# A change to a kernel

A Trainium2 kernel in raw Bass. Each change is traced through the code before it is run; then its result is given, and at the end why.

## The inputs

From the reference program:

~~~python
kernel_name = 'mk_xattn_ffn_d2_seqx_r4_8f49d8'
~~~

The reference program's inputs, by name, type and shape:

~~~text
x: float32 [8, 256, 256]
ctx_768: float32 [8, 256, 192]
mask_BxS_bf1: bool [8, 256]
mask_BxS2_bf1: bool [8, 256]
L0_xattn_Wq: float32 [256, 128]
L0_xattn_Wk: float32 [192, 128]
L0_xattn_Wv: float32 [192, 256]
L0_xattn_W_film_in: float32 [256, 512]
L0_xattn_b_film_in: float32 [512]
L0_xattn_W_film_out: float32 [256, 512]
L0_xattn_b_film_out: float32 [512]
L0_xattn_g_norm_in: float32 [256]
L0_xattn_b_norm_in: float32 [256]
L0_xattn_g_norm_out: float32 [256]
L0_xattn_b_norm_out: float32 [256]
L0_xattn_g_ffn: float32 [256]
L0_xattn_b_ffn: float32 [256]
L0_xattn_W1: float32 [256, 1024]
L0_xattn_b1: float32 [1024]
L0_xattn_W2: float32 [1024, 256]
L0_xattn_b2: float32 [256]
L0_xattn_log_dt: float32 [256]
L0_xattn_A_re: float32 [256, 64]
L0_xattn_A_im: float32 [256, 64]
L0_xattn_C_re: float32 [256, 64]
L0_xattn_C_im: float32 [256, 64]
L0_xattn_D_skip: float32 [256]
L0_xattn_mod_gate: float32 []
L0_ffn_q_nw: float32 [255, 256]
L0_ffn_q_nb: float32 [255]
L0_ffn_q_w1: float32 [256, 256, 16]
L0_ffn_q_b1: float32 [256, 16]
L0_ffn_q_w2: float32 [256, 16, 256]
L0_ffn_q_b2: float32 [256, 256]
L0_ffn_k_nw: float32 [255, 256]
L0_ffn_k_nb: float32 [255]
L0_ffn_k_w1: float32 [256, 256, 16]
L0_ffn_k_b1: float32 [256, 16]
L0_ffn_k_w2: float32 [256, 16, 256]
L0_ffn_k_b2: float32 [256, 256]
L0_ffn_v_nw: float32 [255, 256]
L0_ffn_v_nb: float32 [255]
L0_ffn_v_w1: float32 [256, 256, 16]
L0_ffn_v_b1: float32 [256, 16]
L0_ffn_v_w2: float32 [256, 16, 256]
L0_ffn_v_b2: float32 [256, 256]
L0_ffn_f_nw: float32 [255, 256]
L0_ffn_f_nb: float32 [255]
L0_ffn_f_w1: float32 [256, 256, 16]
L0_ffn_f_b1: float32 [256, 16]
L0_ffn_f_w2: float32 [256, 16, 256]
L0_ffn_f_b2: float32 [256, 256]
L1_xattn_wq: float32 [256, 256]
L1_xattn_bq: float32 [256]
L1_xattn_wk: float32 [192, 256]
L1_xattn_bk: float32 [256]
L1_xattn_wv: float32 [192, 256]
L1_xattn_bv: float32 [256]
L1_xattn_wo: float32 [256, 256]
L1_xattn_bo: float32 [256]
L1_ffn_router_w: float32 [256, 8]
L1_ffn_router_bias: float32 []
L1_ffn_gate_w: float32 [8, 256, 128]
L1_ffn_up_w: float32 [8, 256, 128]
L1_ffn_down_w: float32 [8, 128, 256]
L1_ffn_s_gate_w: float32 [256, 512]
L1_ffn_s_up_w: float32 [256, 512]
L1_ffn_s_down_w: float32 [512, 256]
~~~

## The kernel

This version passes the check below. Parts that the changes do not touch are left out, as marked.

~~~python
from contextlib import ExitStack
import numpy as np
import concourse.bass as bass
from concourse import mybir
ALU = mybir.AluOpType
ACT = mybir.ActivationFunctionType
AX_X = mybir.AxisListType.X
F32 = mybir.dt.float32
BF16 = mybir.dt.bfloat16
I32 = mybir.dt.int32
U8 = mybir.dt.uint8
P = 128
B = 8
S = 256
D = 256
DCTX = 192
CP = DCTX // 2
ST = S // P
DC = D // P
# ... lines 20 to 25 left out
NEG_MASK = -1e30
NEG_TAKEN = -3e38
EPS = 1e-5
NN, NL, LW, DEPTH = 255, 256, 16, 8
H1, DH1 = 16, 16
NE, EI, TOPE = 8, 128, 4
# ... lines 32 to 42 left out
GH = GL * LW
# ... lines 44 to 50 left out
def reached(eng, signal, i, k=None):
    eng.wait_ge(signal.s, i * signal.per + (signal.per if k is None else k))
# ... lines 53 to 73 left out
        self.eng, self.s, self.base, self.per, self.n = eng, handle, turn * per, per, 0
# ... lines 75 to 78 left out
    def wait(self, n=None):
# ... lines 80 to 89 left out
        self.nc, self.ctx, self.dram, self.own = nc, ctx, dram, []
        self.x = self.sb(ctx, "x_tokens", [P, NT, D])
        self.ctxT = self.sb(ctx, "ctx_T", [CP, 2, B * S])
# ... lines 93 to 104 left out
    def sb(self, ctx, name, shape, dt=F32, side="left"):
        return ctx.enter_context(self.nc.sbuf_tensor(name, shape, dt, side=side))
# ... lines 107 to 130 left out
        self.own = []
# ... lines 132 to 141 left out
PARTS = 2 * 32 + 1
BIAS = 5 * D
class FirstWeights:
    LOADS, LATE = 16, 6
    def __init__(self, core, ctx):
        self.dram = core.dram
        def sb(name, shape, dt=F32):
            return core.sb(ctx, "a_" + name, shape, dt)
        wq = sb("wq", [P, DC, P])
        wk = sb("wk", [CP, 2, P])
        wv = sb("wv", [CP, 2, D])
        film = [sb("film_in", [P, DC, 2 * D]), sb("film_out", [P, DC, 2 * D])]
        bias = sb("biases", [PARTS, BIAS])
# ... lines 155 to 165 left out
        self.loaded, self.late = core.lasting_sem("a_loaded"), core.lasting_sem("a_late_loaded")
    def load(self, sp):
        (wq, wk, wv, film, bias, gate, g_in, b_in, g_out, b_out, g_ffn, b_ffn, w1, b1, w2, dft,
         idft, vmask8, tmask8) = self.buffers
        def load(out, in_, signal=self.loaded):
            sp.dma_start(out, in_).then_inc(signal, 16)
        def split(name, p=P):
            return self.dram["L0_xattn_" + name].rearrange("(c p) n -> p c n", p=p)
        def spread(name, n=P):
            return self.dram["L0_xattn_" + name].partition_broadcast(n)
        load(wq[:], split("Wq"))
        load(wk[:], split("Wk", CP))
        load(wv[:], split("Wv", CP))
        load(vmask8[:], self.dram["mask_BxS2_bf1"].rearrange("b s -> (b s)")
             .partition_broadcast(P))
        load(tmask8[:], self.dram["mask_BxS_bf1"])
        load(gate[:], spread("mod_gate"))
        for n, name in enumerate(("b_film_in", "b_film_out")):
            load(bias[:, 2 * D * n:2 * D * (n + 1)], spread(name, PARTS))
        load(bias[:, 4 * D:], spread("b2", PARTS))
        for t, name in ((g_in, "g_norm_in"), (b_in, "b_norm_in"), (g_out, "g_norm_out"),
                        (b_out, "b_norm_out")):
            load(t[:], spread(name))
        for t, name in ((g_ffn, "g_ffn"), (b_ffn, "b_ffn"), (b1, "b1")):
            load(t[:], self.dram["L0_xattn_" + name])
        for n, name in enumerate(("W_film_in", "W_film_out")):
            load(film[n][:], split(name), self.late)
        load(dft[:], self.dram["dft"], self.late)
        load(idft[:], self.dram["idft"], self.late)
        load(w1[:], split("W1"), self.late)
        load(w2[:], split("W2"), self.late)
def first_stage(core, ctx, kr, ki, weights, leaves, tokens):
    nc, dram = core.nc, core.dram
    R = H0 * ST
    HALF = R // 2
    HD = D // 2
    with ExitStack() as own:
        def sb(name, shape, dt=F32):
            return core.sb(own, name, shape, dt)
# ... lines 205 to 208 left out
        loaded, late = weights.loaded, weights.late
        N_LOADS, N_LATE = weights.LOADS, weights.LATE
# ... lines 211 to 233 left out
        neg_mask, half = sb("a_neg_mask", [P, 1]), sb("a_minus_half", [P, ST])
# ... lines 235 to 242 left out
        xnT, qk, score = sb("a_xnT", [P, DC, S]), sb("a_qk", [P, 2, S]), sb("a_score", [P, R, S])
        top = sb("a_top", [P, R, TOPK])
# ... lines 245 to 260 left out
        xT_ps, xT_sb = sig("a_xT_ps"), sig("a_xT_sb")
        proj_ps, proj_sb = sig("a_proj_ps"), sig("a_proj_sb")
        v_ps, v_sb = sig("a_v_ps"), sig("a_v_sb")
# ... lines 264 to 267 left out
        at_ps, at_sb = sig("a_attnT_ps"), sig("a_attnT_sb")
# ... lines 269 to 276 left out
        o_var, o_rs, o_sb, done = sig("a_o_var"), sig("a_o_rstd"), sig("a_o"), sig("a_done")
# ... lines 278 to 281 left out
        scale = float(DH0) ** -0.5
# ... lines 283 to 867 left out
                def values(f, g):
                    at = f * S + g * P
                    for c in range(2):
                        last = pe.matmul(pB[:, g, :], core.ctxT[:, c, at:at + P], wv[:, c, :],
                                         start=(c == 0), stop=(c == 1))
                    return last
# ... lines 874 to 1083 left out
    def __init__(self, core, ctx, name, kinds, tiles=ST, lasting=False):
        self.core, self.kinds, self.tiles = core, kinds, tiles
# ... lines 1086 to 1088 left out
        self.half = core.sb(ctx, name + "_minus_half", [P, tiles])
# ... lines 1090 to 1110 left out
GROUP = 8
# ... lines 1112 to 1114 left out
WORD = 23
WORDS = 2
assert UNITS - 1 <= WORD * WORDS
EXPONENT, FRACTION_BITS = 127, 23
XW = D + 4
# ... lines 1120 to 1158 left out
        do(pool.affine_select(out=self.tri[:], in_=self.tri[:], compare_op=ALU.is_gt, fill=0.0,
                              base=0, pattern=[[1, P]], channel_multiplier=-1))
# ... lines 1161 to 1165 left out
        do(pool.affine_select(out=here, in_=here, compare_op=ALU.is_ge, fill=0.0, base=0,
                              pattern=[[-WORD, WORDS]], channel_multiplier=1))
        do(pool.affine_select(out=here, in_=here, compare_op=ALU.is_ge, fill=0.0, base=WORD - 1,
                              pattern=[[WORD, WORDS]], channel_multiplier=-1))
        n = 0
        for width, step, base, by_row in ((2, P, 0, 1), (4, NL, 0, 0), (NT, P, 0, 1),
                                          (NG8, 1, 0, 0), (NG8, P, 0, 1)):
# ... lines 1173 to 1196 left out
        self.rows = core.dram["group_w"]
# ... lines 1198 to 1202 left out
        at = (f * PAIRS8 + pair) * P
        rows = self.rows[at:at + P]
# ... lines 1205 to 1218 left out
        self.earlier = core.sb(ctx, f"earlier_groups{nf}", [P, nf, NT + 1, NG8], BF16)
# ... lines 1220 to 1223 left out
        self.core, self.tokens, self.leaves = core, tokens, leaves
        self.places, self.rows, self.nw, self.xnT = places, rows, nw, xnT
        def sb(n, shape, dt=F32):
            return core.sb(ctx, "r_" + n, shape, dt)
# ... lines 1228 to 1236 left out
        self.loaded = [core.sem(f"r_loaded{f}") for f in range(self.NF)]
# ... lines 1238 to 1246 left out
        dram = self.core.dram
# ... lines 1248 to 1320 left out
        groups, earlier = self.places.groups, self.places.earlier
        dve.wait_ge(self.G_ps, n + 1)
        at = slice(b * ST, (b + 1) * ST)
# ... lines 1324 to 1376 left out
        self.core, self.leaf_i, self.weights = core, leaf_i, weights
# ... lines 1378 to 1392 left out
        self.core = core
        self.space = core.sb(ctx, "rows_ahead", [P, NT * D])
        self.rows = self.space[:].rearrange("p (b n t d) -> p b n t d", b=self.BATCHES, n=2, t=ST)
# ... lines 1396 to 1410 left out
def group_products(core, name, first, nf, leaves, weights, places, rows, beside, gelu=False,
                   tokens=None, ahead=None):
# ... lines 1413 to 1416 left out
        def sb(n, shape, dt=F32):
            return core.sb(own, f"{name}_{n}", shape, dt)
# ... lines 1419 to 1438 left out
        at = sb("at", [P, NT, NG8])
# ... lines 1440 to 1443 left out
        psY = [core.ps(own, f"{name}_psY{n}", [P, 512]) for n in range(3)]
# ... lines 1445 to 1979 left out
def token_attention(core, leaves, weights, places, rows, leaf_i, ahead):
    nc, dram = core.nc, core.dram
    MASKED, SLOTS4 = 127, 4
    with ExitStack() as own:
        def sb(n, shape, dt=F32):
            return core.sb(own, "t_" + n, shape, dt)
# ... lines 1986 to 1996 left out
        psO, psY = core.ps(own, "t_psO", [P, ST, D]), core.ps(own, "t_psY", [P, DC, S])
        psL, psF = core.ps(own, "t_psL", [P, 2, S]), core.ps(own, "t_psF", [P, 2, S])
        psG = core.ps(own, "t_psG", [P, ST, NG8 + 1])
        loaded, ready = core.sem("t_loaded"), core.sem("t_ready")
# ... lines 2001 to 2019 left out
        with nc.Block() as block:
# ... lines 2021 to 2067 left out
                def weigh(b):
                    act.wait_ge(max_sb, b + 1)
                    for t in range(ST):
                        last = act.activation(p[:, t, :], psS[:, t, :], ACT.Exp,
                                              bias=nmx[:, t:t + 1], scale=float(D) ** -0.5,
                                              accum_out=total[b % 2][:, t:t + 1])
                    last.then_inc(p_sb, 1)
# ... lines 2075 to 2097 left out
            def _(dve):
                def maximum(b):
                    do = Chain(dve, mchain, b, 1)
                    dve.wait_ge(s_ps, b + 1)
                    if b:
                        dve.wait_ge(p_sb, b)
                    do(dve.tensor_reduce(mx[:], psS[:], AX_X, ALU.max))
                    dve.tensor_scalar(nmx[:], mx[:], -float(D) ** -0.5, None, ALU.mult
                                      ).then_inc(max_sb, 1)
                    do.end()
# ... lines 2108 to 2128 left out
                def sides(b):
                    dve.wait_ge(l_ps, b + 1)
                    if b:
                        dve.wait_ge(f_ps, b)
# ... lines 2133 to 2136 left out
                def take(b):
# ... lines 2138 to 2143 left out
                    dve.tensor_copy(rows[:, at, leaf_at(3)], psG[:, :, NG8]).then_inc(g_sb, 1)
# ... lines 2145 to 2151 left out
                dve.memset(places.earlier[:, 0, 0, :], 0.0).then_inc(ready, 1)
                dve.wait_ge(loaded, 16 * 3)
                for c, k in enumerate((P, MASKED)):
                    dve.tensor_scalar(nb[0:k, c:c + 1], nb[0:k, c:c + 1], -1.0, None, ALU.mult
                                      ).then_inc(ready, 1)
                dve.wait_ge(ready, 3)
# ... lines 2158 to 2171 left out
            def _(pe):
# ... lines 2173 to 2196 left out
                def values(b):
                    pe.wait_ge(pT_sb, b + 1)
                    landed(pe, b, 2)
                    if b:
                        pe.wait_ge(y_sb, b)
                    for t in range(ST):
                        for c in range(ST):
                            last = pe.matmul(psO[:, t, :], pT[:, c, t * P:(t + 1) * P],
                                             qkv[b % SLOTS4][:, 2, c, :], start=(c == 0),
                                             stop=(c == ST - 1))
                    last.then_inc(o_ps, 1)
                def turn_y(b):
# ... lines 2209 to 2211 left out
                    transposes(psY, lambda t: rows[:, b * ST + t, 0:D]).then_inc(yT_ps, 1)
# ... lines 2213 to 2221 left out
                def follow(b):
# ... lines 2223 to 2229 left out
                    last.then_inc(f_ps, 1)
# ... lines 2231 to 2239 left out
                for k in range(B + 3):
                    a, b, c, d = k, k - 1, k - 2, k - 3
                    if c == 0:
                        pe.wait_ge(loaded, 16 * 3)
# ... lines 2244 to 2261 left out
QC = H1 // 4
HALVES = 2
SUM_ROW = DH1
def past(eng, signal, count):
# ... lines 2266 to 2280 stand in the diff
        wq, wk, wv, wo, bq, bk, bv, bo = self.buffers
# ... lines 2282 to 2296 stand in the diff
    QK_SLOTS = 3
    with ExitStack() as own:
# ... lines 2299 to 2304 stand in the diff
        v = [sb(f"v{n}", [P, ST, H1, 32]) for n in range(2)]
        top = sb("max", [P, QC, ST, P])
        probT = [sb(f"probT{c}", [P, 4, ST, S]) for c in range(QC)]
        attT = sb("attT", [P, QC, S])
        total = sb("total", [P, HALVES, ST, H1 // 2])
        att, attnT = sb("att", [P, ST, D]), sb("attnT", [P, DC, S])
        norms = Norms(core, own, "c", 1)
        psA = core.ps(own, "c_psA", [P, 4, ST, S])
        psY = [core.ps(own, f"c_psY{n}", [P, 2, S]) for n in range(4)]
        ready, blank = core.sem("c_ready"), core.sem("c_blank")
        ahead_ps, ahead_sb = core.sem("c_first_chunk_ps"), core.sem("c_first_chunk_sb")
        x_in = [core.sem(f"c_x_in{b}") for b in range(B)]
        sig = core.flag
        bias_in, norm, done = (sig("c_" + n) for n in ("bias_in", "norm", "done"))
        raw = [sb(f"raw{n}", [P, 2, ST, S]) for n in range(2)]
        xT_ps, xT_sb, v_ps, v_sb, at_ps, at_sb, f_ps = (
            sig("c_" + n) for n in ("xT_ps", "xT_sb", "v_ps", "v_sb", "at_ps", "at_sb", "f_ps"))
        q_ps, q_sb, k_ps, k_sb, m_ps, m_sb, o_ps, o_sb, t_ps, t_sb = (
            sig("c_" + n, HALVES) for n in ("q_ps", "q_sb", "k_ps", "k_sb", "max_ps", "max_sb",
                                            "o_ps", "o_sb", "t_ps", "t_sb"))
        scores, halved, copied, maxes = (sig("c_" + n, QC) for n in (
# ... lines 2326 to 2336 stand in the diff
                ahead.load(sp)
            @block.gpsimd
            def _(pool):
# ... lines 2340 to 2353 left out
                def front_bias(b):
                    reached(pool, norm, b)
                    pool.tensor_tensor(tiles(b), tiles(b),
                                       bo[:].unsqueeze(1).to_broadcast([P, ST, D]),
                                       ALU.add).then_inc(bias_in.s, 1)
# ... lines 2359 to 2373 stand in the diff
                for b in range(2, B):
                    front(b)
# ... lines 2376 to 2378 left out
                moe_front.root(pool, 0)
            @block.scalar
# ... lines 2381 to 2393 stand in the diff
                    if c >= 2:
                        reached(act, maxes, b, c - 1)
                    elif b:
                        reached(act, maxes, b - 1, c + 3)
                    act.activation(raw[c % 2][:], psA[:, 2:4], ACT.Copy).then_inc(copied.s, 1)
                def weigh(b, c):
                    reached(act, keyed, b, c + 1)
                    act.activation(probT[c][:], psA[:], ACT.Exp, scale=float(DH1) ** -0.5
# ... lines 2402 to 2418 stand in the diff
                queries(0, 0)
                queries(0, 1)
                for b in range(B + 2):
# ... lines 2422 to 2429 stand in the diff
                        weigh(p, 2)
# ... lines 2431 to 2453 stand in the diff
            def _(dve):
                def rows_of(b):
# ... lines 2456 to 2470 left out
                        reached(dve, xT_ps, b - 1)
                    norms.normal(dve, b, 0, xn, rows_of(b)).then_inc(norm.s, 1)
# ... lines 2473 to 2489 stand in the diff
                    dve.tensor_reduce(out[:, 2:4], raw[c % 2][:], AX_X, ALU.max
                                      ).then_inc(maxes.s, 1)
# ... lines 2492 to 2503 stand in the diff
                        o[:, :, :, 0:DH1],
                        total[:, n].unsqueeze(3).to_broadcast([P, ST, H1 // 2, DH1]),
                        ALU.mult).then_inc(t_sb.s, 1)
                    do.end()
                def finish(b):
# ... lines 2509 to 2515 stand in the diff
                dve.wait_ge(blank, 3)
                for t in v:
                    dve.memset(t[:, :, :, SUM_ROW:SUM_ROW + 1], 1.0).then_inc(blank, 1)
# ... lines 2519 to 2521 left out
                dve.wait_ge(loaded, 16 * N_LOADS)
                dve.wait_ge(ready, READY)
# ... lines 2524 to 2526 left out
                for b in range(B + 2):
                    pp, p, n = b - 2, b - 1, b + 1
                    if b == B:
# ... lines 2530 to 2613 stand in the diff
                def score_product(b, c):
                    q, k = qT[b % QK_SLOTS], kT[b % QK_SLOTS]
                    reached(pe, q_sb, b, c // 2 + 1)
                    reached(pe, k_sb, b, c // 2 + 1)
                    if c == 3:
                        reached(pe, exps, b, 1)
                    elif b:
                        reached(pe, exps, b - 1, c + 2)
                    elif c:
# ... lines 2623 to 2645 stand in the diff
                    q, k = qT[b % QK_SLOTS], kT[b % QK_SLOTS]
                    reached(pe, m_sb, b, c // 2 + 1)
                    if c < 2:
                        scores_read(b, c + 3)
                    elif b + 1 < B:
                        scores_read(b + 1, c - 1)
                    else:
# ... lines 2653 to 2659 stand in the diff
                def value_sums(b, n):
# ... lines 2661 to 2690 stand in the diff
                def shares_turned(b):
# ... lines 2692 to 2725 stand in the diff
                x_turned(0)
                query_product(0, 0)
                query_product(0, 1)
                for b in range(B + 2):
# ... lines 2730 to 2778 stand in the diff
NU = NH + NE
class MoeWeights:
    LOADS = 13
    def __init__(self, core, ctx):
        self.dram = core.dram
        def sb(n, shape, dt=F32):
            return core.sb(ctx, "m_" + n, shape, dt)
# ... lines 2786 to 2788 left out
        bias = sb("router_bias", [P, 1])
        lower = sb("lower", [P, NE, NE])
        self.buffers = gate, up, down, router, bias, lower
        self.loaded = core.lasting_sem("m_loaded")
    def load(self, sp):
        gate, up, down, router, bias, lower = self.buffers
        def load(out, in_):
            sp.dma_start(out, in_).then_inc(self.loaded, 16)
        def split(name):
            return self.dram["L1_ffn_" + name].rearrange("(c p) n -> p c n", p=P)
        load(router[:], split("router_w"))
        load(bias[:], self.dram["L1_ffn_router_bias"].partition_broadcast(P))
        load(lower[:].rearrange("p a b -> p (a b)"), self.dram["lower"].partition_broadcast(P))
        for t, name in ((gate, "gate_w"), (up, "up_w")):
            for c in range(DC):
                load(t[:, NH:NU, c, :], self.dram["L1_ffn_" + name][:, c * P:(c + 1) * P, :]
                     .rearrange("e p n -> p e n"))
                load(t[:, 0:NH, c, :], self.dram["L1_ffn_s_" + name][c * P:(c + 1) * P, :]
                     .rearrange("p (u n) -> p u n", n=P))
        load(down[:, NH:NU, :], self.dram["L1_ffn_down_w"].rearrange("e p n -> p e n"))
        load(down[:, 0:NH, :], split("s_down_w"))
class MoeFront:
    def __init__(self, core, ctx):
        def flag(n):
            return Signal(core.lasting_sem("m_" + n))
        self.core = core
        self.xn = core.sb(ctx, "m_xn", [P, MT, D])
        self.xnT = core.sb(ctx, "m_xnT", [P, DC, MS])
        self.norms = Norms(core, ctx, "m", 1, MT, lasting=True)
        self.norm, self.t_ps, self.t_sb = (flag(n) for n in ("norm", "t_ps", "t_sb"))
        self.ready, self.nchain, self.pchain = (core.lasting_sem("m_" + n) for n in (
# ... lines 2820 to 2829 left out
    def set_half(self, pool):
        pool.memset(self.norms.half[:], -0.5).then_inc(self.ready, 1)
        pool.wait_ge(self.ready, 1)
# ... lines 2833 to 2836 left out
    def chunk_turned(self, pe, out, c):
        for t in range(MT):
            last = pe.transpose(out[:, t * P:(t + 1) * P], self.xn[:, t, c * P:(c + 1) * P],
                                self.core.ident[:])
        return last
def moe(core, weights, front):
    nc, dram = core.nc, core.dram
    TURNS = B * S // MS
    with ExitStack() as own:
        def sb(n, shape, dt=F32):
            return core.sb(own, "m_" + n, shape, dt)
        gate, up, down, router, bias, lower = weights.buffers
        loaded, N_LOADS = weights.loaded, weights.LOADS
        xnT = front.xnT
        top = sb("max", [P, MT])
# ... lines 2852 to 2862 left out
        norm, t_ps, t_sb = front.norm, front.t_ps, front.t_sb
        r_ps, cen, exps, weights, shared, out_sb = (
            sig("m_" + n) for n in ("r_ps", "centred", "exps", "weights", "shared", "out_sb"))
# ... lines 2866 to 2871 left out
        with nc.Block() as block:
# ... lines 2873 to 2883 left out
            def _(act):
                def transposed(b):
                    reached(act, t_ps, b)
                    released(act, g_ps, b)
                    act.activation(xnT[:].rearrange("p c s -> p (c s)"),
                                   psX[:].rearrange("p t d -> p (t d)"), ACT.Copy
                                   ).then_inc(t_sb.s, 1)
# ... lines 2891 to 2905 left out
            def _(dve):
# ... lines 2907 to 2913 left out
                def router_weights(do, i):
# ... lines 2915 to 2936 left out
                    dve.tensor_tensor(wt[:], wt[:], total[:].unsqueeze(2).to_broadcast(e8),
                                      ALU.mult).then_inc(weights.s, 1)
# ... lines 2939 to 2978 left out
                dve.wait_ge(loaded, 16 * N_LOADS)
                in_turns(dve, step, TURNS)
            @block.tensor
            def _(pe):
# ... lines 2983 to 3032 left out
                pe.wait_ge(loaded, 16 * N_LOADS)
                in_turns(pe, step, TURNS)
def program(nc, dram):
    with ExitStack() as ctx:
        core = Core(nc, ctx, dram)
        leaf_i = core.sb(ctx, "leaf_rows", [P, NT, 4], I32)
        with ExitStack() as tables:
            leaves = Leaves(core, tables)
            tokens = TokenFactors(core, tables)
            with ExitStack() as first:
                kr = core.sb(first, "kernel_re", [P, 2, D])
                ki = core.sb(first, "kernel_im", [P, 2, D])
                weights = FirstWeights(core, first)
                core.phase(first_stage, first, kr, ki, weights, leaves, tokens)
            with ExitStack() as ffn:
                weights = GroupWeights(core, ffn)
                rows = core.sb(ffn, "token_rows", [P, NT, XW])
# ... lines 3050 to 3065 left out
def _layout(inputs):
# ... lines 3067 to 3084 left out
    def columns(v):
        return np.ascontiguousarray(v.reshape(-1, P).T)
    for n in ("L0_xattn_g_ffn", "L0_xattn_b_ffn", "L0_xattn_b1", "mask_BxS_bf1"):
        a[n] = columns(a[n])
    def padded(w):
        out = np.zeros((w.shape[0], H1, 32), w.dtype)
# ... lines 3091 to 3098 stand in the diff
    for n in ("L0_xattn_mod_gate", "L1_ffn_router_bias"):
        a[n] = a[n].reshape(1)
    return a
def _tables():
# ... lines 3103 to 3110 left out
    leaf_units = np.repeat(np.eye(GL), LW, axis=1)
    tri = np.triu(np.ones((P, P)), 1)
# ... lines 3113 to 3120 stand in the diff
    from concourse.bass_utils import run_bass_kernel_spmd as _run
    nc = _bacc.Bacc("TRN2", target_bir_lowering=False, num_devices=1)
    arrays = _layout(inputs)
    arrays.update({k: np.ascontiguousarray(v, dtype=np.float32) for k, v in _tables().items()})
    dram = {}
# ... lines 3126 to 3128 left out
        dram[name] = nc.dram_tensor(f"in_{name}", a.shape, _mybir.dt.from_np(a.dtype),
                                    kind="ExternalInput").ap()
# ... lines 3131 to 3134 left out
~~~

## The check

Each version is built for the chip and then run in the instruction-level simulator with its race detector on. The run must end, and the outputs must be finite and agree with the reference within bounds. A version can fail by a data race, a semaphore race, a deadlock, NaN or inf, wrong values, a read of memory that it has not written, or a refusal by the build. The simulator fills memory that was never written with NaN and refuses most reads of bytes that still belong to an earlier tile.

## Change 1, to the kernel above

~~~diff
--- before.py
+++ after.py
@@ -2266,15 +2266,16 @@
     if count > 0:
         eng.wait_ge(signal.s, count)
 class SecondWeights:
-    LOADS = 7 + H1
+    LOADS = 8 + H1
     def __init__(self, core, ctx):
         self.dram = core.dram
         def sb(n, shape):
             return core.sb(ctx, "c_" + n, shape, side="right")
-        wq, wk = sb("wq", [P, DC, QC * P]), sb("wk", [CP, 2, QC * P])
+        wq, wk = sb("wq", [P, DC, D]), sb("wk", [CP, 2, D])
         wv, wo = sb("wv", [CP, 2, D]), sb("wo", [P, DC, D])
         bq, bk = sb("bq", [P, QC]), sb("bk", [P, QC])
         bv, bo = sb("bv", [P, D]), sb("bo", [P, D])
+        self.own = sb("own_rows", [P, 2])
         self.buffers = wq, wk, wv, wo, bq, bk, bv, bo
         self.loaded = core.lasting_sem("c_loaded")
     def load(self, sp):
@@ -2282,15 +2283,16 @@
         dram = self.dram
         def load(out, in_):
             sp.dma_start(out, in_).then_inc(self.loaded, 16)
-        load(wq[:], dram["c_wq"].rearrange("(c p) n -> p c n", p=P))
-        load(wk[:], dram["c_wk"].rearrange("(c p) n -> p c n", p=CP))
+        load(wq[:], dram["L1_xattn_wq"].rearrange("(c p) n -> p c n", p=P))
+        load(wk[:], dram["L1_xattn_wk"].rearrange("(c p) n -> p c n", p=CP))
         load(wv[:], dram["L1_xattn_wv"].rearrange("(c p) n -> p c n", p=CP))
         load(bq[:], dram["c_bq"])
         load(bk[:], dram["c_bk"])
+        load(self.own[:], dram["own_rows"])
         load(bv[:], dram["L1_xattn_bv"].partition_broadcast(P))
         load(bo[:], dram["L1_xattn_bo"].partition_broadcast(P))
         for h in range(H1):
-            r = h % 8 * DH1
+            r = (4 * (h % 2) + h % 8 // 2) * DH1
             load(wo[r:r + DH1, h // 8, :], dram["c_wo"][32 * h:32 * h + DH1, :])
 def second_attention(core, weights, last, ahead, moe_front):
     nc, dram = core.nc, core.dram
@@ -2299,6 +2301,7 @@
         def sb(n, shape, dt=F32):
             return core.sb(own, "c_" + n, shape, dt)
         wq, wk, wv, wo, bq, bk, bv, bo = weights.buffers
+        own_rows = weights.own
         loaded, N_LOADS = weights.loaded, weights.LOADS
         xn, xnT = sb("xn", [P, ST, D]), sb("xnT", [P, DC, S])
         qT, kT = ([sb(f"{w}{n}", [P, QC, S]) for n in range(QK_SLOTS)] for w in ("qT", "kT"))
@@ -2326,11 +2329,15 @@
             "scores", "halved", "copied", "maxes"))
         keyed, exps = sig("c_keyed", QC), sig("c_exps", QC)
         nchain, dchain, pchain = (core.sem("c_" + n) for n in ("dve_norm", "dve", "pool"))
-        READY = 1 + 4
-        KEYS_AT, QUERIES_AT = (2, 2), (2, 3)
-        SHIFTS_AT, SUMS_AT, TURNED_AT = (0, 1), (0, 3), (3, 0)
-        def keys_at(b, n):
-            return psY[0] if (b, n) == (0, 1) else psY[KEYS_AT[n]]
+        READY = 1 + 8
+        SUM_AT = (SUM_ROW, 0)
+        VALUES, KEYS = psY[0], psY[3]
+        def turns(b):
+            return psY[1 + b % 2]
+        def beside(b):
+            return psY[2 - b % 2]
+        def head_at(c, r):
+            return 8 * (c // 2) + 2 * r + c % 2
         with nc.Block() as block:
             @block.sync
             def _(sp):
@@ -2359,15 +2366,16 @@
                 pool.memset(norms.half[:], -0.5).then_inc(ready, 1)
                 pool.wait_ge(last.added, 16 * NT)
                 front(0)
-                pool.wait_ge(ready, 1)
+                pool.wait_ge(loaded, 16 * N_LOADS)
+                for j in range(8):
+                    pool.wait_ge(ready, 1 + j)
+                    pool.affine_select(out=bk[:, j % 2::2], in_=bk[:, j % 2::2],
+                                       compare_op=ALU.not_equal, fill=-1.0,
+                                       base=-(32 * (j // 2) + SUM_AT[j % 2]),
+                                       pattern=[[0, QC // 2]], channel_multiplier=1
+                                       ).then_inc(ready, 1)
                 front_root(0)
                 front(1)
-                pool.wait_ge(loaded, 16 * N_LOADS)
-                for j in range(4):
-                    pool.wait_ge(ready, 1 + j)
-                    pool.affine_select(out=bk[:], in_=bk[:], compare_op=ALU.not_equal, fill=-1.0,
-                                       base=-(32 * j + SUM_ROW), pattern=[[0, QC]],
-                                       channel_multiplier=1).then_inc(ready, 1)
                 front_bias(0)
                 front_root(1)
                 front_bias(1)
@@ -2381,13 +2389,14 @@
             def _(act):
                 def turned_x(b):
                     reached(act, xT_ps, b)
-                    act.activation(xnT[:], psY[1][:], ACT.Copy).then_inc(xT_sb.s, 1)
+                    act.activation(xnT[:], (beside(b - 1) if b else turns(0))[:], ACT.Copy
+                                   ).then_inc(xT_sb.s, 1)
                 def queries(b, n):
-                    reached(act, q_ps, b, n + 1)
-                    for c in range(2):
-                        last = act.activation(qT[b % QK_SLOTS][:, 2 * n + c, :],
-                                              psY[QUERIES_AT[n]][:, c, :], ACT.Identity,
-                                              bias=bq[:, 2 * n + c:2 * n + c + 1])
+                    reached(act, q_ps, b, n + 1 if b else 2)
+                    for c in (2 * n, 2 * n + 1):
+                        last = act.activation(qT[b % QK_SLOTS][:, c, :], turns(b)[:, n, :],
+                                              ACT.Identity, bias=bq[:, c:c + 1],
+                                              scale=own_rows[:, c % 2:c % 2 + 1])
                     last.then_inc(q_sb.s, 1)
                 def copy(b, c):
                     reached(act, scores, b, c + 1)
@@ -2402,17 +2411,18 @@
                                    ).then_inc(exps.s, 1)
                 def heads(b, n):
                     reached(act, o_ps, b, n + 1)
-                    act.activation(attT[:, 2 * n:2 * n + 2, :], psY[SUMS_AT[n]][:], ACT.Copy
+                    act.activation(attT[:, 2 * n:2 * n + 2, :], turns(b + 1)[:], ACT.Copy
                                    ).then_inc(o_sb.s, 1)
                 def turned_back(b):
                     reached(act, at_ps, b)
-                    act.activation(attnT[:], psY[1][:], ACT.Copy).then_inc(at_sb.s, 1)
+                    act.activation(attnT[:], beside(b + 2)[:], ACT.Copy).then_inc(at_sb.s, 1)
                 def moe_turned():
                     act.wait_ge(ahead_ps, 1)
-                    act.activation(moe_front.xnT[:, 0, :], psY[2][:].rearrange("p a s -> p (a s)"),
+                    act.activation(moe_front.xnT[:, 0, :], KEYS[:].rearrange("p a s -> p (a s)"),
                                    ACT.Copy).then_inc(ahead_sb, 1)
                     reached(act, moe_front.t_ps, 0)
-                    act.activation(moe_front.xnT[:, 1, :], psY[1][:].rearrange("p a s -> p (a s)"),
+                    act.activation(moe_front.xnT[:, 1, :],
+                                   beside(B)[:].rearrange("p a s -> p (a s)"),
                                    ACT.Copy).then_inc(moe_front.t_sb.s, 1)
                 act.wait_ge(loaded, 16 * N_LOADS)
                 turned_x(0)
@@ -2422,8 +2432,8 @@
                     pp, p, n = b - 2, b - 1, b + 1
                     if b < B:
                         copy(b, 0)
-                    if 0 <= p < B:
-                        heads(p, 0)
+                    if 0 < b < B:
+                        queries(b, 1)
                     if 0 <= pp < B:
                         turned_back(pp)
                     if 0 <= p < B:
@@ -2431,23 +2441,22 @@
                     if b < B:
                         copy(b, 1)
                     if 0 <= p < B:
+                        heads(p, 0)
+                    if n < B:
+                        turned_x(n)
+                    if 0 <= p < B:
                         weigh(p, 3)
                     if b < B:
                         copy(b, 2)
-                    if 0 <= p < B:
-                        if p == B - 1:
-                            moe_turned()
-                        heads(p, 1)
-                    if n < B:
-                        turned_x(n)
-                    if b < B:
-                        weigh(b, 0)
                     if n < B:
                         queries(n, 0)
                     if b < B:
+                        weigh(b, 0)
                         copy(b, 3)
-                    if n < B:
-                        queries(n, 1)
+                    if p == B - 1:
+                        moe_turned()
+                    if 0 <= p < B:
+                        heads(p, 1)
                     if b < B:
                         weigh(b, 1)
             @block.vector
@@ -2473,17 +2482,19 @@
                 def values(b):
                     reached(dve, v_ps, b)
                     heads_of = [t.rearrange("p t (h d) -> p t h d", h=H1) for t in (
-                        psY[1][:], bv[:].unsqueeze(1).to_broadcast([P, ST, D]))]
+                        VALUES[:], bv[:].unsqueeze(1).to_broadcast([P, ST, D]))]
                     dve.tensor_tensor(v[b % 2][:, :, :, 0:DH1], *heads_of, ALU.add
                                       ).then_inc(v_sb.s, 1)
                 def keys(b, n):
-                    reached(dve, k_ps, b, n + 1)
-                    dve.tensor_tensor(kT[b % QK_SLOTS][:, 2 * n:2 * n + 2, :], keys_at(b, n)[:],
-                                      bk[:, 2 * n:2 * n + 2].unsqueeze(2).to_broadcast([P, 2, S]),
-                                      ALU.add).then_inc(k_sb.s, 1)
+                    reached(dve, k_ps, b, n + 1 if b else 2)
+                    for c in (2 * n, 2 * n + 1):
+                        last = dve.tensor_scalar(kT[b % QK_SLOTS][:, c, :], KEYS[:, n, :],
+                                                 own_rows[:, c % 2:c % 2 + 1], bk[:, c:c + 1],
+                                                 ALU.mult, ALU.add)
+                    last.then_inc(k_sb.s, 1)
                 def maximum(b, c):
                     reached(dve, scores, b, c + 1)
-                    out = top[:, c].rearrange("p t (r k) -> p r t k", k=32)[:, :, :, SUM_ROW]
+                    out = top[:, c].rearrange("p t (r k) -> p r t k", k=32)[:, :, :, SUM_AT[c % 2]]
                     dve.tensor_reduce(out[:, 0:2], psA[:, 0:2], AX_X, ALU.max
                                       ).then_inc(halved.s, 1)
                     reached(dve, copied, b, c + 1)
@@ -2492,12 +2503,12 @@
                 def shift_rows(b, n):
                     reached(dve, m_ps, b, n + 1)
                     rows = qT[b % QK_SLOTS][:, 2 * n:2 * n + 2, :]
-                    dve.tensor_tensor(rows, psY[SHIFTS_AT[n]][:], rows, ALU.add
+                    dve.tensor_tensor(rows, (turns(b) if n else KEYS)[:], rows, ALU.add
                                       ).then_inc(m_sb.s, 1)
                 def divided(b, n):
                     do = Chain(dve, dchain, HALVES * b + n, 1)
                     reached(dve, t_ps, b, n + 1)
-                    o = psY[TURNED_AT[n]][:].rearrange("p t (h d) -> p t h d", d=32)
+                    o = (VALUES if n else turns(b + 1))[:].rearrange("p t (h d) -> p t h d", d=32)
                     do(dve.reciprocal(total[:, n], o[:, :, :, SUM_ROW]))
                     dve.tensor_tensor(
                         att[:, :, n * P:(n + 1) * P].rearrange("p t (h d) -> p t h d", d=DH1),
@@ -2509,7 +2520,7 @@
                     reached(dve, f_ps, b)
                     reached(dve, bias_in, b)
                     x_i = core.x[:, b * ST:(b + 1) * ST, :]
-                    dve.tensor_tensor(x_i, psY[2][:], x_i, ALU.add).then_inc(done.s, 1)
+                    dve.tensor_tensor(x_i, VALUES[:], x_i, ALU.add).then_inc(done.s, 1)
                 for t in v:
                     dve.memset(t[:], 0.0).then_inc(blank, 1)
                 dve.memset(top[:], 0.0).then_inc(blank, 1)
@@ -2530,84 +2541,74 @@
                         moe_front.statistics(dve, 0)
                     if b < B:
                         maximum(b, 0)
+                    if 0 < b < B:
+                        keys(b, 1)
                     if n < B:
                         normalise(n)
-                    if 0 <= pp < B:
-                        finish(pp)
                     if b == B:
                         moe_front.normalise(dve, 0)
                     if b < B:
                         maximum(b, 1)
+                        values(b)
+                        shift_rows(b, 0)
                     if 0 <= p < B:
                         divided(p, 0)
                     if b < B:
-                        values(b)
-                        shift_rows(b, 0)
+                        maximum(b, 2)
                     if n < B:
                         keys(n, 0)
-                    if b < B:
-                        maximum(b, 2)
                     if n + 1 < B:
                         statistics(n + 1)
                     if b < B:
                         maximum(b, 3)
+                    if 0 <= pp < B:
+                        finish(pp)
+                    if b < B:
+                        shift_rows(b, 1)
                     if 0 <= p < B:
                         divided(p, 1)
-                    if b < B:
-                        shift_rows(b, 1)
-                    if n < B:
-                        keys(n, 1)
             @block.tensor
             def _(pe):
                 def x_turned(b):
                     reached(pe, norm, b)
-                    if b:
-                        reached(pe, v_sb, b - 1)
+                    if b > 2:
+                        reached(pe, at_sb, b - 3)
+                    elif b == 2:
+                        reached(pe, m_sb, 0, 2)
+                    out = beside(b - 1) if b else turns(0)
                     for t in range(ST):
                         for c in range(DC):
-                            last = pe.transpose(psY[1][:, c, t * P:(t + 1) * P],
+                            last = pe.transpose(out[:, c, t * P:(t + 1) * P],
                                                 xn[:, t, c * P:(c + 1) * P], core.ident[:])
                     last.then_inc(xT_ps.s, 1)
-                def value_product(b):
-                    if b > 1:
-                        reached(pe, at_sb, b - 2)
-                    elif b:
-                        reached(pe, m_sb, 0, 2)
-                    else:
-                        reached(pe, xT_sb, 0)
-                    for g in range(ST):
-                        for k in range(2):
-                            at = b * S + g * P
-                            last = pe.matmul(psY[1][:, g, :], core.ctxT[:, k, at:at + P],
-                                             wv[:, k, :], start=(k == 0), stop=(k == 1))
-                    last.then_inc(v_ps.s, 1)
+                def value_product(b, g):
+                    if b > 1 and g == 0:
+                        reached(pe, t_sb, b - 2, 2)
+                    elif b and g == 0:
+                        reached(pe, v_sb, 0)
+                    for k in range(2):
+                        at = b * S + g * P
+                        last = pe.matmul(VALUES[:, g, :], core.ctxT[:, k, at:at + P],
+                                         wv[:, k, :], start=(k == 0), stop=(k == 1))
+                    if g == ST - 1:
+                        last.then_inc(v_ps.s, 1)
                 def head_product(out, w, src, n, signal):
-                    for c in range(2):
-                        at = (2 * n + c) * P
-                        for k in range(2):
-                            last = pe.matmul(out[:, c, :], w[:, k, at:at + P], src(k),
-                                             start=(k == 0), stop=(k == 1))
+                    for k in range(2):
+                        last = pe.matmul(out[:, n, :], w[:, k, n * P:(n + 1) * P], src(k),
+                                         start=(k == 0), stop=(k == 1))
                     last.then_inc(signal.s, 1)
                 def query_product(b, n):
-                    reached(pe, xT_sb, b)
                     if n == 0:
-                        reached(pe, k_sb, b, 1)
-                    elif b > 1:
-                        reached(pe, o_sb, b - 2, 2)
+                        reached(pe, xT_sb, b)
                     elif b:
-                        reached(pe, q_sb, 0, 2)
-                    head_product(psY[QUERIES_AT[n]], wq, lambda k: xnT[:, k, :], n, q_ps)
+                        reached(pe, q_sb, b, 1)
+                    head_product(turns(b), wq, lambda k: xnT[:, k, :], n, q_ps)
                 def key_product(b, n):
                     if n and b:
-                        reached(pe, q_sb, b, 1)
-                    elif b > 2:
-                        reached(pe, done, b - 3)
-                    elif b == 2:
-                        reached(pe, k_sb, 1, 2)
+                        reached(pe, k_sb, b, 1)
                     elif b:
-                        reached(pe, q_sb, 0, 1)
-                    head_product(keys_at(b, n), wk, lambda k: core.ctxT[:, k, b * S:(b + 1) * S], n,
-                                 k_ps)
+                        reached(pe, m_sb, b - 1, 1)
+                    head_product(KEYS, wk, lambda k: core.ctxT[:, k, b * S:(b + 1) * S], n, k_ps)
                 def scores_read(b, count):
                     reached(pe, halved, b, count)
                     reached(pe, copied, b, count)
@@ -2623,23 +2624,21 @@
                         scores_read(0, c)
                     for t in range(ST):
                         for r in range(4):
-                            rows = slice(32 * r, 32 * r + DH1)
+                            rows = slice(32 * r, 32 * r + (32 if c % 2 else DH1))
                             last = pe.matmul(psA[:, r, t, :], q[rows, c, t * P:(t + 1) * P],
                                              k[rows, c, :], start=True, stop=True)
                     last.then_inc(scores.s, 1)
                 def shift_turned(b, n):
                     reached(pe, maxes, b, 2 * (n + 1))
-                    if n and b + 1 < B:
-                        reached(pe, xT_sb, b + 1)
-                    elif n:
-                        reached(pe, v_sb, b)
+                    if n == 0:
+                        reached(pe, k_sb, b, 2)
                     elif b:
-                        reached(pe, o_sb, b - 1, 1)
+                        reached(pe, o_sb, b - 1, 2)
                     else:
-                        reached(pe, k_sb, 0, 2)
+                        reached(pe, q_sb, 0, 2)
                     for c in range(2):
                         for t in range(ST):
-                            last = pe.transpose(psY[SHIFTS_AT[n]][:, c, t * P:(t + 1) * P],
+                            last = pe.transpose((turns(b) if n else KEYS)[:, c, t * P:(t + 1) * P],
                                                 top[:, 2 * n + c, t, :], core.ident[:])
                     last.then_inc(m_ps.s, 1)
                 def keyed_product(b, c):
@@ -2653,7 +2652,7 @@
                         reached(pe, exps, b, c)
                     for g in range(ST):
                         for r in range(4):
-                            rows = slice(32 * r, 32 * r + SUM_ROW + 1)
+                            rows = slice(32 * r, 32 * r + (32 if c % 2 else SUM_ROW + 1))
                             last = pe.matmul(psA[:, r, g, :], k[rows, c, g * P:(g + 1) * P],
                                              q[rows, c, :], start=True, stop=True)
                     last.then_inc(keyed.s, 1)
@@ -2661,30 +2660,29 @@
                     reached(pe, v_sb, b)
                     if n:
                         reached(pe, t_sb, b, 1)
-                    elif b:
-                        reached(pe, t_sb, b - 1, 2)
+                    elif b + 1 < B:
+                        reached(pe, q_sb, b + 1, 2)
                     else:
-                        reached(pe, m_sb, 0, 1)
+                        reached(pe, at_sb, b - 2)
                     for c in range(2):
                         reached(pe, exps, b, 2 * n + c + 1)
                         for g in range(ST):
                             for r in range(4):
-                                last = pe.matmul(psY[SUMS_AT[n]][32 * r:32 * r + 32, c, :],
-                                                 v[b % 2][:, g, 4 * (2 * n + c) + r, :],
+                                last = pe.matmul(turns(b + 1)[32 * r:32 * r + 32, c, :],
+                                                 v[b % 2][:, g, head_at(2 * n + c, r), :],
                                                  probT[2 * n + c][:, r, g, :],
                                                  start=(g == 0), stop=(g == ST - 1))
                     last.then_inc(o_ps.s, 1)
                 def heads_turned(b, n):
                     reached(pe, o_sb, b, n + 1)
-                    if n and b + 1 < B:
-                        reached(pe, m_sb, b + 1, 1)
-                    elif n == 0 and b + 1 < B:
-                        reached(pe, q_sb, b + 1, 2)
-                    elif n == 0:
-                        reached(pe, o_sb, b - 1, 2)
+                    if n and b:
+                        reached(pe, done, b - 1)
+                    elif n:
+                        reached(pe, v_sb, 1)
+                    out = VALUES if n else turns(b + 1)
                     for t in range(ST):
                         for c in range(2):
-                            last = pe.transpose(psY[TURNED_AT[n]][:, t, c * P:(c + 1) * P],
+                            last = pe.transpose(out[:, t, c * P:(c + 1) * P],
                                                 attT[:, 2 * n + c, t * P:(t + 1) * P],
                                                 core.ident[:])
                     last.then_inc(t_ps.s, 1)
@@ -2692,34 +2690,29 @@
                     reached(pe, t_sb, b)
                     if b + 1 < B:
                         reached(pe, m_sb, b + 1, 2)
-                    else:
-                        reached(pe, moe_front.t_sb, 0)
                     for t in range(ST):
                         for c in range(DC):
-                            last = pe.transpose(psY[1][:, c, t * P:(t + 1) * P],
+                            last = pe.transpose(beside(b + 2)[:, c, t * P:(t + 1) * P],
                                                 att[:, t, c * P:(c + 1) * P], core.ident[:])
                     last.then_inc(at_ps.s, 1)
                 def moe_turn():
                     reached(pe, moe_front.norm, 0)
-                    reached(pe, done, B - 2)
-                    moe_front.chunk_turned(pe, psY[2][:].rearrange("p a s -> p (a s)"), 0
+                    reached(pe, m_sb, B - 1, 1)
+                    moe_front.chunk_turned(pe, KEYS[:].rearrange("p a s -> p (a s)"), 0
                                            ).then_inc(ahead_ps, 1)
                     reached(pe, at_sb, B - 2)
-                    moe_front.chunk_turned(pe, psY[1][:].rearrange("p a s -> p (a s)"), 1
+                    moe_front.chunk_turned(pe, beside(B)[:].rearrange("p a s -> p (a s)"), 1
                                            ).then_inc(moe_front.t_ps.s, 1)
-                def output_product(b):
-                    reached(pe, at_sb, b)
-                    if b + 2 < B:
-                        reached(pe, k_sb, b + 2, 2)
-                    elif b + 1 < B:
-                        reached(pe, done, b - 1)
-                    else:
-                        pe.wait_ge(ahead_sb, 1)
-                    for t in range(ST):
-                        for c in range(DC):
-                            last = pe.matmul(psY[2][:, t, :], attnT[:, c, t * P:(t + 1) * P],
-                                             wo[:, c, :], start=(c == 0), stop=(c == DC - 1))
-                    last.then_inc(f_ps.s, 1)
+                def output_product(b, t):
+                    if t == 0:
+                        reached(pe, at_sb, b)
+                        if b + 2 < B:
+                            reached(pe, v_sb, b + 2)
+                    for c in range(DC):
+                        last = pe.matmul(VALUES[:, t, :], attnT[:, c, t * P:(t + 1) * P],
+                                         wo[:, c, :], start=(c == 0), stop=(c == DC - 1))
+                    if t == ST - 1:
+                        last.then_inc(f_ps.s, 1)
                 pe.wait_ge(loaded, 16 * N_LOADS)
                 key_product(0, 0)
                 key_product(0, 1)
@@ -2730,49 +2723,50 @@
                     pp, p, n = b - 2, b - 1, b + 1
                     if b < B:
                         score_product(b, 0)
-                    if 0 <= p < B:
-                        value_sums(p, 0)
+                        value_product(b, 0)
                     if 0 <= pp < B:
                         shares_turned(pp)
                     if 0 <= p < B:
                         keyed_product(p, 2)
-                    if 0 <= pp < B:
-                        output_product(pp)
+                        value_sums(p, 0)
                     if b < B:
                         score_product(b, 1)
+                        value_product(b, 1)
+                    if n < B:
+                        x_turned(n)
+                    if 0 <= p < B:
+                        keyed_product(p, 3)
+                    if b < B:
+                        shift_turned(b, 0)
                     if 0 <= p < B:
                         heads_turned(p, 0)
-                    if b < B:
-                        value_product(b)
-                    if 0 <= p < B:
-                        keyed_product(p, 3)
                     if b == B:
                         moe_turn()
+                    if n < B:
+                        query_product(n, 0)
                     if b < B:
-                        shift_turned(b, 0)
+                        score_product(b, 2)
+                    if 0 <= pp < B:
+                        output_product(pp, 0)
                     if n < B:
                         key_product(n, 0)
                     if b < B:
-                        score_product(b, 2)
+                        keyed_product(b, 0)
                     if 0 <= p < B:
                         value_sums(p, 1)
-                    if n < B:
-                        x_turned(n)
-                    if b < B:
-                        keyed_product(b, 0)
-                    if n < B:
-                        query_product(n, 0)
                     if b < B:
                         score_product(b, 3)
+                    if 0 <= pp < B:
+                        output_product(pp, 1)
+                    if n < B:
+                        key_product(n, 1)
+                    if b < B:
+                        keyed_product(b, 1)
+                        shift_turned(b, 1)
                     if 0 <= p < B:
                         heads_turned(p, 1)
                     if n < B:
                         query_product(n, 1)
-                    if b < B:
-                        keyed_product(b, 1)
-                        shift_turned(b, 1)
-                    if n < B:
-                        key_product(n, 1)
 MT = 4
 MS = MT * P
 NH = SI // P
@@ -3091,8 +3085,11 @@
         out[:, :, 0:DH1] = w.reshape(-1, H1, DH1)
         return out.reshape(-1, H1 * 32)
     for n in "qk":
-        a["c_w" + n] = padded(a.pop("L1_xattn_w" + n))
-        a["c_b" + n] = columns(padded(a.pop("L1_xattn_b" + n)[None, :]))
+        heads = a.pop("L1_xattn_b" + n).reshape(2, 4, 2, DH1)
+        spread = np.zeros((2, 2, 4, 2, DH1), heads.dtype)
+        for half in range(2):
+            spread[:, half, :, half] = heads[:, :, half]
+        a["c_b" + n] = columns(spread)
     a["c_wo"] = np.ascontiguousarray(padded(a.pop("L1_xattn_wo").T).T)
     for n in ("mask_BxS_bf1", "mask_BxS2_bf1"):
         a[n] = a[n].view(np.uint8)
@@ -3113,8 +3110,9 @@
     counts = np.concatenate([P * np.arange(NT), np.arange(TILES),
                              np.tril(np.ones((NG, NG)), -1).ravel()])
     lower = np.tril(np.ones((NE, NE)), -1).ravel()
+    own_rows = np.stack([np.arange(P) // DH1 % 2 == half for half in range(2)], 1)
     return {"dft": dft, "idft": idft, "kernel_dft": kd, "leaf_units": leaf_units, "tri": tri,
-            "counts": counts, "lower": lower}
+            "counts": counts, "lower": lower, "own_rows": own_rows}
 def kernel(**inputs):
     import concourse.bacc as _bacc
     from concourse import mybir as _mybir
~~~

### Trace

1. Hunks in order.
- SecondWeights: `LOADS = 8 + H1`, `wq` [P,2,256], `wk` [CP,2,256], new `own` [P,2], unpadded weight sources, `wo` row order.
- second_attention setup: `own_rows`; `READY = 1 + 8`; `SUM_AT = (16, 0)`; `VALUES`=psY[0], `KEYS`=psY[3]; `turns`, `beside`, `head_at`.
- Pool: eight selects on `bk`, placed before `front_root(0)`.
- ScalarE: `queries` with a pointer scale; new banks; new order.
- VectorE: `keys` as `tensor_scalar`; `SUM_AT`; new banks; new order.
- TensorE: new waits, split `value_product` and `output_product`, `query_product` and `key_product` per half bank, new order.
- Host: spread biases, `own_rows` table.

2. Loads. wq, wk, wv, bq, bk, own, bv, bo make 8, plus 16 for wo: 24 = `LOADS`. SBUF falls by 2 KiB in each of wq and wk, and own adds 8 bytes, so space shrinks. `own_rows` is bool but `dtype=np.float32` converts it.

3. Head layout. Product n covers heads 8n..8n+7 at 16 rows each. Chunk c=2n+half keeps rows with p//16%2 == half, so rows 32r+16·half hold head 8n+2r+half, which is `head_at(c, r)`. Bias: `spread[:, half, :, half] = heads[:, :, half]`, shapes (2,4,16) on both sides; flattened to 4 rows of 128 it is chunk 2n+half. These agree.

4. Is the shift row free? Half 0 uses row 32r+16, half 1 row 32r+0; both are masked to zero in q and have zero bias. In k, `bk` is -1 there: j=0 gives base -16 on columns 0,2; j=1 gives base 0 on columns 1,3; j=7 gives base -96. The slice has 2 columns and the pattern count `QC // 2` is 2. Score rows for half 1 are all 32: q's row 0 is still 0, so -1 contributes nothing. The shift comes later, since `shift_turned` waits for `maxes`. The keyed product takes 17 rows or 32, both including the shift row. `top` is zeroed and written only at `SUM_AT[c % 2]`, so its transpose lands on that row.

5. Output order. In `divided`, position 4·(c%2)+r in half n holds head 8n+2r+c%2. For h=5: `4*(1)+5%8//2` = 6, offset 96; position 4+2=6. For h=14: n=1, 0+3=3; head 8+6+0. Both match. `v` keeps `SUM_ROW` 16, as `divided` reads.

6. Pool `ready`: memset gives 1; the selects wait for 1..8 and raise it to 9 = `READY`. Could `front_root(0)` before the last select read an unfinished `norms.half`? The wait at j=0 covers it. Nothing in the printed loop waits for VectorE.

7. Operands. `tensor_scalar` reads one PSUM tensor and two fp32 [P,1] scalars; the Trainium skill's VectorE page asks two pointer scalars to share a dtype, and they do. The activation takes scale and bias as [P,1] pointers, which the ScalarE page allows. K=32 at partitions 0/32/64/96 is a legal row tile. Row tile r writes bank r of psA, so different row tiles do not share a bank.

8. Half-bank products. `key_product(b,1)` writes the bank that `keys(b,0)` reads. Do they collide? It waits `k_sb, b, 1`; for b=0 both reads wait for count 2. `query_product` is the same through `q_sb`. Its `start=True` clears bits over the whole bank, but the other half's group is already finished, so no sum is lost. Likewise `value_product(b,1)` and `output_product(pp,1)` begin after the other half's group stopped.

9. Banks psY[1]/psY[2]. `turns(b)` is 1 for even b, 2 for odd; `beside(b)` = `turns(b+1)`.
- b=0: x_turned(0), queries(0) in 1; x_turned(1), queries(1) in 2. `shift_turned(0,1)` in 1 waits q_sb 2.
- b=1: `value_sums(0,0)` in 2 waits q_sb(1,2)=4. `x_turned(2)` in 1 waits m_sb(0,2). `heads_turned(0,0)` in 2 waits o_sb 1; `value_sums(0,1)` waits t_sb 1; `shift_turned(1,1)` waits o_sb(0,2).
- b=2: `shares_turned(0)` in 2 waits m_sb(1,2); `value_sums(1,0)` in 1 waits q_sb(2,2); `x_turned(3)` in 2 waits at_sb(0).
- b=8: `shares_turned(6)` in 2 waits m_sb(7,2); `value_sums(7,0)` in 1 waits at_sb(5), the last reader of 1. `moe_turn` writes 2 after at_sb(6) and KEYS after m_sb(7,1).
- b=9: `shares_turned(7)` in 1 waits t_sb(7). MoE data sits in 2, so the dropped `moe_front.t_sb` wait guards nothing here.

10. VALUES. `value_product(b,0)` waits t_sb(b-2,2), or v_sb(0) at b=1. `output_product(pp,0)` waits v_sb(b). `heads_turned(p,1)` waits done(pp), or v_sb(1) for p=0. At b=8, `output_product(6)` has only at_sb(6): that follows t_sb(6), a count of 14, which covers divided(5,1). At b=9, at_sb(7) follows divided(7,1). KEYS: `shift_turned(b,0)` waits k_sb(b,2), `key_product(n,0)` waits m_sb(b,1). Closed.

11. SBUF reuse. `queries(n,0)` overwrites slot (b-2)%3: q_ps comes after keyed(b-2,3) in TensorE order, and the skill's TensorE page says matmuls complete in order. `values(b)` overwrites v[b%2]: divided(b-2,1) ran earlier on VectorE after its t_ps. attT, att, attnT and probT writers wait on products issued after the last reader. xnT: `turned_x(n)` follows `queries(b,1)`, which waited for q_ps(b,2).

12. Deadlock, b=3. TensorE: score(3,0) needs queries(3,0) and keys(3,0), both in trip 2. value_sums(2,0) needs queries(3,1), second on ScalarE, fed by the end of trip 2. x_turned(4) needs normalise(4), after max(3,0) and keys(3,1). keyed(2,3) needs copy(3,1) and max(3,1). shift_turned(3,0) needs keys(3,1). heads_turned(2,0) needs heads(2,0), before turned_x(4). output_product(1,0) needs values(3), placed before shift_rows(3,0). score(3,3) needs weigh(3,0), after queries(4,0), fed by the earlier query_product(4,0). key_product(4,1) needs keys(4,0), before max(3,3). shift_turned(3,1) needs heads(2,1), after copy(3,3). heads_turned(2,1) needs finish(1), before shift_rows(3,1). All point backwards.

13. Last trips. At b=8 ScalarE runs heads(7,0), weigh(7,3), moe_turned, heads(7,1); TensorE gives heads_turned(7,0), moe_turn, value_sums(7,1). The order matches. VectorE normalises MoE before divided(7,0), needing only batches 0 and 1, long finished, and Pool's root. `ahead_sb` has no waiter left, which is harmless. The opening VectorE lines that call keys(0,·) are left out; they are unchanged.

14. Weighing. No fault was found. The riskiest access is the write of `value_sums(b,0)` into the bank that holds the next batch's second query half; `reached(pe, q_sb, b + 1, 2)` closes it, with `at_sb, b - 2` at the end. The forecast is a pass; the remaining risk lies in the left-out lines.

Verdict before the run: it passes the check (chance of passing: 88 in 100).

### Result

The version passed the check.

## Why change 1 passed

A near version failed with a data race:

~~~text
PsumBankConflict: PSUM bank conflict (core 0): DVE READ(c_psY3) and the earlier PE WRITE(c_psY3) both use PSUM bank 7, partitions 0-31, and nothing orders them: the earlier instruction is PE instruction #2564 and engine DVE is only synchronized with PE instructions through #2562.
Prior Instruction I-25597 :  PE Matmult out=[dt.float32@c_psY3_set+256:[[512, 128], [1, 256]]] in=[dt.float32@ctx_T_set+2048:[[4096, 96], [1, 256]], dt.float32@c_wk_set+384:[[512, 96], [1, 128]]] start_tensor_calc=False stop_tensor_calc=True tile_size=(128, 128) tile_position=(0, 0)  update:S[c_k_ps]++1
[cut]
~~~

From that version to this one:

~~~diff
--- before.py
+++ after.py
@@ -2393,5 +2393,5 @@
                                    ).then_inc(xT_sb.s, 1)
                 def queries(b, n):
-                    reached(act, q_ps, b, n + 1)
+                    reached(act, q_ps, b, n + 1 if b else 2)
                     for c in (2 * n, 2 * n + 1):
                         last = act.activation(qT[b % QK_SLOTS][:, c, :], turns(b)[:, n, :],
@@ -2487,5 +2487,5 @@
                                       ).then_inc(v_sb.s, 1)
                 def keys(b, n):
-                    reached(dve, k_ps, b, n + 1)
+                    reached(dve, k_ps, b, n + 1 if b else 2)
                     for c in (2 * n, 2 * n + 1):
                         last = dve.tensor_scalar(kT[b % QK_SLOTS][:, c, :], KEYS[:, n, :],
@@ -2583,6 +2583,8 @@
                     last.then_inc(xT_ps.s, 1)
                 def value_product(b, g):
-                    if b and g == 0:
-                        reached(pe, t_sb, b - 1, 2)
+                    if b > 1 and g == 0:
+                        reached(pe, t_sb, b - 2, 2)
+                    elif b and g == 0:
+                        reached(pe, v_sb, 0)
                     for k in range(2):
                         at = b * S + g * P
~~~

The weakest place is batch 0's half-bank products. `key_product(0, 0)` and `key_product(0, 1)` are issued back to back, and with b = 0 neither branch of `key_product` waits. The first fills columns 0-255 of `KEYS`, which is `psY[3]`; the second fills columns 256-511 of the same 2 KiB bank. `reached(dve, k_ps, b, n + 1 if b else 2)` makes VectorE's first read wait for both. For later batches, `reached(pe, k_sb, b, 1)` holds the second product until that read is over.

The near version waited for `n + 1`, so 1 at b = 0, n = 0. Its message shows this: the write at `c_psY3_set+256`, with `ctx_T_set+2048` (k = 1, batch 0) and `c_wk_set+384` (k = 1, n = 1), is the last matmul of `key_product(0, 1)`, PE #2564. VectorE was synchronized only through #2562, likely the end of `key_product(0, 0)`.

The deciding rule is the Trainium skill's on PSUM: two engines must not access one bank × quadrant together, even at disjoint columns. The message applies it.

`queries` had the same gap on `turns(0)`: `query_product(0, 1)` has no wait. Its line now also waits for 2. That gap was not reported in the near run, which stopped at `c_psY3`. The third difference, in `value_product`, is a separate matter from this race: the near version waited there for `t_sb` of batch b-1, which needs `heads_turned(b - 1, 1)`, issued later in the same TensorE trip, so it could not have been met.

The trace in hindsight. The forecast was right. Step 8 decided it: "for b=0 both reads wait for count 2", for keys and queries alike. No step's conclusion is false, but step 6 misplaces `front_root(0)` "before the last select": the diff puts it after the whole loop of selects, and the wait for `ready` at j = 0 covers `norms.half` all the same. Step 10 is incomplete, too: a `t_sb` count of 14 (6·2 + 2) covers not only divided(5,1), which it names, but divided(6,1), the last reader of `VALUES` before `output_product(6, 0)`. For `value_product(b, 0)` it leaves unjoined that `heads_turned(b - 2, 1)` had already waited for `done` of batch b-3. Step 11 asserts attT, att, attnT and probT in one clause without tracing them; the printed order bears it out. Step 13 rests on left-out opening VectorE lines. The pass settles these doubts for the simulator only; a chip run is not run.

To carry over. When a product is split into two halves of one PSUM bank, check for the first batch as well as later ones that the reader of half 0 waits for half 1's write, or that half 1's write waits for that read; disjoint columns do not separate two engines.
